# A change to a kernel

A Trainium2 kernel in raw Bass for eight cores. Each change is traced through the code before it is run; then its result is given, and at the end why.

## The inputs

From the reference program:

~~~python
kernel_name = 'mk_early_fusion_d1_tok_img1024_r4_94bd29'
~~~

The reference program's inputs, by name, type and shape, before any split over the cores:

~~~text
x: float32 [32, 3, 96, 96]
txt: float32 [32, 32, 256]
L0_tok_W: float32 [256, 768]
L0_tok_b: float32 [256]
L0_tok_pos_embd: float32 [1, 36, 256]
L0_attn_Wqkv: float32 [768, 256]
L0_attn_Wg: float32 [16, 256]
L0_attn_bg: float32 [16]
L0_attn_Wb: float32 [16, 256]
L0_attn_bb: float32 [16]
L0_attn_Wout: float32 [256, 256]
L0_ffn_router_w: float32 [256, 8]
L0_ffn_w1: float32 [8, 256, 256]
L0_ffn_w2: float32 [8, 256, 256]
L0_ffn_shared_gate_up: float32 [256, 512]
L0_ffn_shared_down: float32 [256, 256]
L0_ffn_shared_gate_w: float32 [256, 1]
~~~

## The kernel

This version passes the check below. Parts that the changes do not touch are left out, as marked.

~~~python
from contextlib import ExitStack
import concourse.bass as bass
from concourse import mybir
F32 = mybir.dt.float32
I32 = mybir.dt.int32
U32 = mybir.dt.uint32
ALU = mybir.AluOpType
ACT = mybir.ActivationFunctionType
AX = mybir.AxisListType
P = 128
CORES = 8
B_ALL = 32
B = B_ALL // CORES
D = 256
KD = D // P
H, DH = 16, 16
PATCHES, TXT = 36, 32
T = PATCHES + TXT
PD = 768
KP = PD // P
E = 8
# ... lines 22 to 24 left out
STEPS = (PATCHES, TXT)
TILES = len(STEPS)
# ... lines 27 to 34 stand in the diff
ROWS = DH // HALVES
LANES = B * H
assert HALVES * LANES == P
QUAD = H * HALVES
QUADS = P // QUAD
# ... lines 40 to 49 left out
NORMS_AT = ((0, STEPS[0]), (2 * STEPS[0], 2 * STEPS[0] + STEPS[1]))
NORMS = 2 * sum(STEPS)
FIRST_NORMS = STEPS[0]
NORM_BANK = (6, 4)
# ... lines 54 to 60 stand in the diff
PIECES = 3
PIECE = KP // PIECES
UNITS = E + 2
UP_BANKS = 3
# ... lines 65 to 71 left out
LAST_BANKS = (1, 2, 3, 4)
# ... lines 73 to 75 left out
CELL_BANK = {(0, 0): 6, (0, 1): 1, (0, 2): 2, (1, 0): 5, (1, 1): 6}
CELL_GROUPS = tuple(CELL_BANK)
# ... lines 78 to 83 stand in the diff
    a, b = GROUPS[i][grp]
    return min(b, a + CELL_MOST)
# ... lines 86 to 90 left out
SUM_END = tuple(g[-1][1] for g in SUMS)
SUM0 = (0, len(SUMS[0]))
READS = 3
OLAST0 = (0, CHUNKS[0] - SUM_END[0])
# ... lines 95 to 105 stand in the diff
def fused_block(nc, patches, txt, consts, w_patch, w_qkvg, w_out, w_router, w_up, w_down, w_shared_up,
                w_shared_down, outs):
    with ExitStack() as ctx:
        def sb(name, shape, dt=F32):
            return ctx.enter_context(nc.sbuf_tensor(name, shape, dt))
        def per_tile(name, shape_of, dt=F32):
            return [sb(f"{name}{i}", shape_of(i), dt) for i in range(TILES)]
        def sem(name):
            return ctx.enter_context(nc.semaphore(name))
        cst = sb("cst", [P, CONSTS])
# ... lines 116 to 118 left out
        wq_room = sb("wq_room", [P, KD * (3 * D + 2 * QUAD)])
# ... lines 120 to 122 left out
        wu = sb("wu", [P, E, KD, F])
        wd = sb("wd", [P, E, KD, D])
        wsu = sb("wsu", [P, KD, 2 * F])
        wsd = sb("wsd", [P, KD, D])
        mean_w = sb("mean_w", [P, P])
# ... lines 128 to 134 stand in the diff
        sq = per_tile("sq", lambda i: [P, KD, TOK[i]])
        vare = per_tile("vare", lambda i: [SUB[i], PARTS[i]])
# ... lines 137 to 161 stand in the diff
        query_norms = [inv[:, NORMS_AT[i][1]:NORMS_AT[i][1] + STEPS[i]] for i in range(TILES)]
        beta_v = per_tile("beta_v", lambda i: [P, STEPS[i]])
# ... lines 164 to 175 left out
        S = sb("S", [P, sum(CHUNKS), ROWS, DH])
# ... lines 177 to 198 left out
        cb = wq_room[:, 0:(E + 1) * TOK[0]].rearrange("p (t e) -> p e t", e=E + 1)
        hs = [room[:, 0:(E + 1) * KD * TOK[i]].rearrange("p (e k t) -> p e k t", e=E + 1, k=KD)
# ... lines 201 to 209 stand in the diff
        def stats(phase, i):
            return bank[5 if (phase, i) == (0, 1) else 0]
        def kk_sums(i):
            return bank[PAIR_BANK[i]][:, PAIRS_AT[i]:PAIRS_AT[i] + CHUNKS[i] * KK]
        def qk_sums(i):
            return bank[QK_BANK[i]][:, 0:CHUNKS[i] * QK]
        def cell_operands(i, grp):
            a, b = GROUPS[i][grp][0], cell_end(i, grp)
            at = (b - a) * C * DH
            keys, ends = (bank[CELL_BANK[i, grp]][:, n * at:(n + 1) * at] for n in range(2))
# ... lines 220 to 225 stand in the diff
            sem(n) for n in ("ld_const", "ld_wk", "ld_wvg", "ld_wq", "ld_txt", "ld_out", "ld_router",
                             "ld_up", "ld_down", "ld_shared"))
# ... lines 228 to 244 stand in the diff
         pool_kend, pool_gq, pool_qdec, pool_read, pool_hw) = (
            sem(n) for n in ("pool_const", "pool_rstd", "pool_kkp", "pool_qkp", "pool_gam", "pool_beta", "pool_xv",
                             "pool_xk", "pool_solve", "pool_X", "pool_kend", "pool_gq", "pool_qdec", "pool_read",
                             "pool_hw"))
        (dve_const, dve_h, dve_xc, dve_vare, dve_x2, dve_kkp, dve_n2, dve_z, dve_newton, dve_beta, dve_gi, dve_bgi,
         dve_first, dve_A, dve_xk, dve_solve, dve_X, dve_PQ, dve_prod, dve_w, dve_terms, dve_S, dve_o,
         dve_h1, dve_lg, dve_z9, dve_route, dve_comb, dve_hprod, dve_hw, dve_out, dve_scaled, dve_acc) = (
            sem(n) for n in ("dve_const", "dve_h", "dve_xc", "dve_vare", "dve_x2", "dve_kkp", "dve_n2", "dve_z",
# ... lines 253 to 257 left out
        def norm_no(phase, i):
            return phase * TILES + i
# ... lines 260 to 266 stand in the diff
                   .then_inc(keys_done, 1)
            def product(s):
                left = C - 1 - s
                if s == 0:
                    eng.wait_ge(dve_A, (i + 1) * (C - 1))
                    eng.wait_ge(keys_done, at + 1)
                    eng.wait_ge(pool_xv, group_no(i, grp) + 1)
                if at or s:
                    eng.wait_ge(done, at * (C - 1) + s)
                shape = [P, b - a, left, ROWS + DH]
# ... lines 277 to 279 left out
            def subtract(s):
                left = C - 1 - s
                eng.wait_ge(product_done, at * (C - 1) + s + 1)
                eng.tensor_tensor(X[i][:, a:b, s + 1:C], X[i][:, a:b, s + 1:C], room[:, 0:b - a, 0:left],
                                  ALU.subtract).then_inc(done, 1)
            return [keys] + [part for s in range(C - 1) for part in (lambda s=s: product(s), lambda s=s: subtract(s))]
        def key_products(eng, i, done):
            eng.wait_ge(act_k, i + 1)
            k = k_s[i].rearrange("p b k (n c) -> p (b k) n c", c=C)
            out = kk_prod[i][:].rearrange("p b k n s -> p (b k) n s")
            for c in range(1, C):
                at = c * (c - 1) // 2
                eng.tensor_tensor(out[:, :, :, at:at + c],
                                  k[:, :, :, c:c + 1].to_broadcast([P, B * KD, CHUNKS[i], c]), k[:, :, :, 0:c],
                                  ALU.mult).then_inc(done, 1)
        @block.sync
        def _(sp):
            for n in range(PIECES):
                at = slice(n * PIECE, (n + 1) * PIECE)
                sp.dma_start(xin[:, at], patches[:, at]).then_inc(ld_patch[n], 16)
# ... lines 300 to 338 stand in the diff
            sp.dma_start(wsu[:], w_shared_up).then_inc(ld_shared, 16)
            sp.dma_start(wsd[:], w_shared_down).then_inc(ld_shared, 16)
            sp.dma_start(wd[:], w_down).then_inc(ld_down, 16)
# ... lines 342 to 349 stand in the diff
                else:
                    sp.wait_ge(dve_acc, E + 1)
                sp.dma_start(outs[i], out_s[i][:]).then_inc(out_stored[i], 16)
            for i in range(TILES):
                sp.wait_ge(out_stored[i], 16)
        @block.tensor
        def _(pe):
            def matmuls(dst, pairs, done=None):
                for n, (l, r) in enumerate(pairs):
                    mm = pe.matmul(dst, l, r, start=(n == 0), stop=(n == len(pairs) - 1))
                if done is not None:
                    mm.then_inc(done, 1)
            def means(phase, i):
                src = (h, h1)[phase][i]
# ... lines 364 to 386 left out
            def by_lane(dst, pairs_of, done):
                for b in range(B):
                    matmuls(dst[b * QUAD:(b + 1) * QUAD], pairs_of(b), done if b == B - 1 else None)
            def lane_deviations(i):
                t, s = STEPS[i], SUB[i]
                def of(col):
                    def pairs(b):
                        part, first = divmod(b * t, s)
                        return [(col[:, part:part + 1].to_broadcast([s, QUAD]), ident[0:s, first:first + t])]
                    return pairs
# ... lines 397 to 399 left out
                by_lane(bank[RSTD_BANK[i]][:, t:2 * t], of(vare[i]), None)
                pe.wait_ge(pool_rstd, i + 1)
# ... lines 402 to 409 stand in the diff
                        [(wq[:, d, first:first + P], xc[i][:, d, :]) for d in range(KD)],
                        (pe_q, pe_k, pe_v)[m] if blk == KD - 1 else None)
            def gates(i):
                t = STEPS[i]
# ... lines 414 to 417 left out
                for m in range(2):
                    first = 3 * D + m * QUAD
                    by_lane(bank[GATE_BANK[i]][:, m * t:(m + 1) * t],
# ... lines 421 to 427 stand in the diff
                    pe.wait_ge(dve_A, C - 1)
                head_sums(kk_sums(i), lambda b, blk: kk_prod[i][:, b, blk].rearrange("p n s -> p (n s)"), pe_kk)
            def first_key_norms():
                pe.wait_ge(act_ksq, 1)
                head_sums(bank[NORM_BANK[0]][:, 0:FIRST_NORMS], lambda b, blk: k_sq[0][:, b, blk], pe_n2)
            def other_norms(i, m, done=None):
                pe.wait_ge((act_ksq, act_qsq)[m], i + 1)
                if i == 0:
                    pe.wait_ge(act_guard, 1)
                at = NORMS_AT[i][m] - FIRST_NORMS
                head_sums(bank[NORM_BANK[1]][:, at:at + STEPS[i]], lambda b, blk: (k_sq, q_sq)[m][i][:, b, blk], done)
            def query_products(i):
                pe.wait_ge(pool_qkp, (i + 1) * C)
                if i == 0:
                    pe.wait_ge(dve_vare, TILES)
# ... lines 443 to 455 left out
            def heads_turned(i):
# ... lines 457 to 459 left out
                rows = o_lane[i][:].rearrange("p (q r) t -> p q r t", r=QUADS)
                for b in range(B):
                    for r in range(QUADS):
                        mm = pe.matmul(by_turn[r * QUAD:(r + 1) * QUAD, :, b], ident[:, b * QUAD:(b + 1) * QUAD],
# ... lines 464 to 474 left out
            def router(i):
# ... lines 476 to 481 left out
                for part in range(PARTS[i]):
                    at = LOGITS + part * 16
# ... lines 484 to 486 left out
            def up(i, u, dst, x):
# ... lines 488 to 492 left out
                for f in range(KD):
                    cols = slice(f * P, (f + 1) * P)
                    shared = slice((u - E) * F + f * P, (u - E) * F + (f + 1) * P)
                    matmuls(dst[:, f * t:(f + 1) * t],
                            [(wu[:, u, d, cols] if u < E else wsu[:, d, shared], x[:, d, :]) for d in range(KD)],
                            pe_up if f == KD - 1 else None)
# ... lines 499 to 505 stand in the diff
                        pe.wait_ge(dve_scaled, old + 1)
                    else:
# ... lines 508 to 513 left out
            def down(n):
                e, t = FIRST_DOWN[n], TOK[0]
                if n == 0:
                    pe.wait_ge(ld_down, 16)
                    pe.wait_ge(dve_PQ, TILES * C)
# ... lines 519 to 523 left out
                for blk in range(KD):
                    cols = slice(blk * P, (blk + 1) * P)
                    for f in range(KD):
                        mm = pe.matmul(bank[5 + blk][:, 0:t], wd[:, e, f, cols] if e < E else wsd[:, f, cols],
# ... lines 528 to 571 left out
            for n in range(PIECES):
                pe.wait_ge(ld_patch[n], 16)
                pe.wait_ge(ld_wpatch[n], 32 if n == PIECES - 1 else 16)
                for blk in range(KD):
                    for k in range(n * PIECE, (n + 1) * PIECE):
                        mm = pe.matmul(bank[(7, 6)[blk]][:, 0:TOK[0]], wp[:, k, blk * P:(blk + 1) * P], xin[:, k, :],
                                       start=(k == 0), stop=(k == KP - 1))
                    if n == PIECES - 1:
                        mm.then_inc(pe_patch, 1)
# ... lines 581 to 585 left out
            for blk in range(KD):
                project(0, 2, blk)
            lane_deviations(0)
# ... lines 589 to 594 stand in the diff
            other_norms(0, 1)
            variances(0, 1)
            for blk in range(KD):
                project(1, 1, blk)
# ... lines 599 to 601 left out
            gates(1)
            other_norms(1, 0)
            for blk in range(KD):
# ... lines 605 to 614 stand in the diff
            heads_turned(0)
            warm(WARM_TURN)
# ... lines 617 to 655 left out
        def _(act):
            act.preload_act_table_set("silu_and_others")
            for n in range(PIECES):
                at = slice(n * PIECE, min((n + 1) * PIECE, KP - 1))
# ... lines 660 to 670 left out
            def lane_deviations(i):
# ... lines 672 to 676 left out
                act.activation(copies, sums[:, t:2 * t].unsqueeze(1).to_broadcast([P, i + 1, t]), ACT.Copy,
                               scale=EPS_N2).then_inc(act_guard, 1)
            def roots():
                act.wait_ge(dve_newton, NEWTON + 1)
                act.activation(inv[:, FIRST_NORMS:NORMS], newt[:, FIRST_NORMS:NORMS], ACT.Sqrt).then_inc(act_root, 1)
            def projected(dst, at, i, ready, done):
                act.wait_ge(ready, i + 1)
                act.activation(dst[i].rearrange("p b k t -> p k b t"), by_batch(at, i), ACT.Copy).then_inc(done, 1)
            def keys(i):
                projected(k_s, 2, i, pe_k, act_k)
                act.activation(k_sq[i][:].rearrange("p b k t -> p k b t"), by_batch(2, i), ACT.Square)\
                   .then_inc(act_ksq, 1)
            def queries(i):
                projected(q_s, 1, i, pe_q, act_q)
# ... lines 691 to 697 stand in the diff
                for m in range(2):
                    act.activation(gate_t[i][:, m], gate_z[i][:, m], ACT.Tanh, scale=0.5, bias=half_gate[:, m:m + 1])\
                       .then_inc(act_tanh, 1)
                act.wait_ge(act_tanh, 2 * (i + 1))
                act.activation(gate[i][:], gate_t[i][:], ACT.Copy, scale=0.5, bias=0.5).then_inc(act_gate, 1)
# ... lines 703 to 710 left out
            def negated_values(i, c):
# ... lines 712 to 719 left out
                act.activation(prod[:, :, :, DH], X[i][:, c, :, 0:ROWS].rearrange("p c r -> p r c"), ACT.Copy,
                               scale=-1.0).then_inc(act_neg, 1)
            def cells(i, grp):
# ... lines 723 to 726 left out
                else:
                    act.wait_ge(pool_X, (POOL_SOLVES.index((i, grp)) + 1) * (C - 1))
                act.wait_ge(pool_kend, group_no(i, grp) + 1)
                if grp or i:
                    act.wait_ge(dve_PQ, (i + 1) * C)
                if (i, grp) == (1, 1):
                    act.wait_ge(dve_terms, GROUPS[0][0][1])
                act.activation(ends, kend[i][:, a:b], ACT.Copy).then_inc(act_cells, 1)
                act.activation(keys, X[i][:, a:b, :, ROWS:], ACT.Copy).then_inc(act_cells, 1)
            def sums(i, n):
                a, b = SUMS[i][n]
                act.wait_ge(pe_sums, SUM0[i] + n + 1)
                act.activation(o_lane[i][:, :, a * C:b * C].rearrange("p r (n c) -> p n r c", c=C),
                               bank[4][:, 0:(b - a) * ROWS * C].rearrange("p (n r c) -> p n r c", r=ROWS, c=C),
                               ACT.Copy).then_inc(act_sums, 1)
            def heads_turned(i):
                act.wait_ge(pe_turned, i + 1)
                act.activation(o_heads[i][:], bank[4][:, 0:TURNS * TOK[i]].rearrange("p (q t) -> p q t", q=TURNS),
                               ACT.Copy).then_inc(act_turned, 1)
            def hidden(e):
                if e < EARLY[0]:
                    act.wait_ge(dve_scaled, e + 1)
                    src = hs[0][:, e]
                else:
                    act.wait_ge(pe_up, e + 1)
                    src = blocks(1 + e % UP_BANKS, 0)
                act.activation(hs[0][:, e], src, ACT.Silu).then_inc(act_hs, 1)
            def last_hidden(e):
                n = LAST_UP.index(e)
                if e < EARLY[1]:
                    act.wait_ge(dve_scaled, EARLY[0] + e + 1)
                    src = hs[1][:, e]
                else:
                    act.wait_ge(pe_up, UNITS + n + 1)
                    src = blocks(LAST_BANKS[n % len(LAST_BANKS)], 1)
                act.activation(hs[1][:, e], src, ACT.Silu).then_inc(act_hs, 1)
            def last_tokens_turned():
                act.wait_ge(pe_h1, 1)
                act.activation(out_s[1][:], bank[7][0:TOK[1], 0:D], ACT.Copy).then_inc(act_h1, 1)
# ... lines 766 to 769 left out
            keys(0)
# ... lines 771 to 776 stand in the diff
            values(1)
# ... lines 778 to 783 stand in the diff
            act.preload_act_table_set("silu_and_others")
            for c in range(CHUNKS[0]):
                if c:
                    negated_values(0, c)
# ... lines 788 to 793 stand in the diff
            todo = [lambda: heads_turned(0), lambda: squares(1, 0), lambda: deviations(0), lambda: hidden(0), lambda: hidden(1),
# ... lines 795 to 812 left out
                last_hidden(e)
# ... lines 814 to 820 stand in the diff
            pool.wait_ge(pool_const, POOL_CLEARED)
# ... lines 822 to 826 left out
            def query_products(i):
                pool.wait_ge(act_k, i + 1)
                pool.wait_ge(act_q, i + 1)
                q, k = (ap[i].rearrange("p b k (n c) -> p (b k) n c", c=C) for ap in (q_s, k_s))
                out = qk_prod[i][:].rearrange("p b k n s -> p (b k) n s")
                for c in range(C):
                    at = c * (c + 1) // 2
# ... lines 834 to 840 left out
            def by_dim(ap):
# ... lines 842 to 844 left out
            def decays(i):
                n = CHUNKS[i]
                alpha = gate[i][:, 0].rearrange("p (n c) -> p n c", c=C)
                pool.memset(gam[i][:].rearrange("p n c m -> p n (c m)")[:, :, 1:C * (C + 1):C + 2], 1.0)\
                    .then_inc(pool_const, 1)
                pool.wait_ge(act_gate, i + 1)
                pool.wait_ge(pool_const, POOL_CLEARED + i + 1)
                pool.tensor_copy(gam[i][:, :, 0, 0], alpha[:, :, 0]).then_inc(pool_gam, 1)
                for c in range(1, C):
                    pool.wait_ge(pool_gam, i * C + c)
                    pool.tensor_tensor(gam[i][:, :, c, 0:c + 1], gam[i][:, :, c - 1, 0:c + 1],
                                       alpha[:, :, c:c + 1].to_broadcast([P, n, c + 1]), ALU.mult).then_inc(pool_gam, 1)
            def value_weights(i):
                pool.wait_ge(act_gate, i + 1)
# ... lines 859 to 872 stand in the diff
                inv_q = query_norms[i].rearrange("p (n c) -> p n c", c=C)
                pool.wait_ge(dve_newton, QUERIES_END[i])
                pool.tensor_tensor(first_q[i][:], gam[i][:, :, :, 0], inv_q, ALU.mult).then_inc(pool_gq, 1)
                pool.wait_ge(dve_gi, i + 1)
# ... lines 877 to 883 stand in the diff
                g = CHUNK0[i] + c
                grp = group_of(i, c)
                if i:
                    if c < SUM_END[0]:
                        pool.wait_ge(pe_sums, next(n + 1 for n, (a, b) in enumerate(SUMS[0]) if a <= c < b))
                    else:
                        pool.wait_ge(dve_o, c - SUM_END[0] + 1)
                if g == 0:
                    for first in (0, DH // 2):
                        pool.memset(read[:, 0, first:first + DH // 2], 0.0).then_inc(pool_read, 1)
# ... lines 894 to 961 left out
        def _(dve):
            dve.memset(mean_w[:], 1.0 / D).then_inc(dve_const, 1)
            dve.memset(terms[:, :, :, C], 0.0).then_inc(dve_S, 1)
# ... lines 965 to 970 stand in the diff
                    dve.wait_ge(pe_patch, blk + 1)
                    ins = dve.scalar_tensor_tensor(
                        h[0][:, blk].rearrange("p (b t) -> p b t", b=B),
                        bank[(7, 6)[blk]][:, 0:TOK[0]].rearrange("p (b t) -> p b t", b=B),
# ... lines 975 to 977 left out
            def centred(phase, i):
                t = TOK[i]
                dve.wait_ge(pe_mean, norm_no(phase, i) + 1)
# ... lines 981 to 983 left out
            def variance(phase, i):
                dve.wait_ge(pe_var, norm_no(phase, i) + 1)
# ... lines 986 to 999 left out
            def guarded(turn):
                width = (FIRST_NORMS, NORMS - FIRST_NORMS)[turn]
                at = turn * FIRST_NORMS
# ... lines 1003 to 1040 left out
            def couplings(i):
# ... lines 1042 to 1060 left out
                def with_products():
                    dve.wait_ge(dve_bgi, i + 1)
                    dve.wait_ge(pe_kk, i + 1)
                    for c in range(1, C):
                        at = c * (c - 1) // 2
# ... lines 1066 to 1068 left out
            def query_couplings(i):
                qk = qk_sums(i).rearrange("p (n s) -> p n s", s=QK)
                def couple(c):
                    at = c * (c + 1) // 2
# ... lines 1073 to 1083 left out
            def chunk(i, c, fill):
                g = CHUNK0[i] + c
                shape = [P, ROWS, C, DH]
# ... lines 1087 to 1097 left out
                in_bank = CELL_FROM[i, grp] <= n < CELL_MOST
# ... lines 1099 to 1106 left out
                else:
# ... lines 1108 to 1112 left out
                    dve.wait_ge(act_neg, g)
                    dve.tensor_reduce(W[i][:, c], prod[:], AX.X, ALU.add, negate=True).then_inc(dve_w, 1)
                    fill()
                fill()
                if g == sum(CHUNKS) - 1:
# ... lines 1118 to 1126 stand in the diff
                                  ends.unsqueeze(1).to_broadcast(shape), ALU.mult)\
                   .then_inc(dve_terms, 1)
# ... lines 1129 to 1134 left out
            def residual(i):
                dve.wait_ge(pe_wout, i + 1)
                dve.tensor_tensor(h1[i][:], blocks(7, i), h[i][:], ALU.add).then_inc(dve_h1, 1)
            ROUTE = [11 + 2 * n for n in PARTS]
            def routing(i):
                s, n, r = SUB[i], PARTS[i], sum(ROUTE[:i])
                shape = [s, n, E]
# ... lines 1142 to 1190 left out
            def shared_product(i):
                if i == 0:
                    count, src = UNITS, bank[1 + (E + 1) % UP_BANKS]
                    dve.wait_ge(act_hs, E + 1)
                else:
                    n = LAST_UP.index(E + 1)
                    count, src = UNITS + n + 1, bank[LAST_BANKS[n % len(LAST_BANKS)]]
# ... lines 1198 to 1201 left out
            def weighted(e):
# ... lines 1203 to 1206 left out
                dve.wait_ge(comb_in, 16)
                dve.tensor_tensor(hs[0][:, e], hprod[0][:] if e == E else hs[0][:, e],
                                  cb[:, e].unsqueeze(1).to_broadcast([P, KD, TOK[0]]), ALU.mult).then_inc(dve_hw, 1)
            def final():
                t = TOK[0]
                dve.wait_ge(pe_down, 1)
                for blk in range(KD):
                    ins = dve.tensor_tensor(out_s[0][:, blk], bank[5 + blk][:, 0:t], h1[0][:, blk], ALU.add)
                ins.then_inc(dve_out, 1)
            def scaled(i, e):
# ... lines 1217 to 1224 stand in the diff
                dve.wait_ge(pe_up, count)
                dve.wait_ge(act_rstd, i + 1)
                dve.tensor_tensor(hs[i][:, e], blocks(at, i),
                                  rstd_all[i][:].unsqueeze(1).to_broadcast([P, KD, TOK[i]]), ALU.mult)\
                   .then_inc(dve_scaled, 1)
            def added(n):
                e = LAST_DOWN[n]
                dve.wait_ge(pe_last_down, n + 1)
                if n == 0:
                    dve.wait_ge(act_h1, 1)
                    dve.wait_ge(dve_comb, TILES)
# ... lines 1236 to 1301 left out
def kernel(x, txt, L0_tok_W, L0_tok_b, L0_tok_pos_embd, L0_attn_Wqkv, L0_attn_Wg, L0_attn_bg, L0_attn_Wb, L0_attn_bb,
           L0_attn_Wout, L0_ffn_router_w, L0_ffn_w1, L0_ffn_w2, L0_ffn_shared_gate_up, L0_ffn_shared_down,
           L0_ffn_shared_gate_w):
    import numpy as np
    import concourse.bacc as bacc
    from concourse.bass_utils import run_bass_kernel_spmd
    def a(v):
# ... lines 1309 to 1330 stand in the diff
        "w_down": a(L0_ffn_w2).reshape(E, KD, P, D).transpose(2, 0, 1, 3),
        "w_shared_up": blocked(L0_ffn_shared_gate_up),
        "w_shared_down": blocked(L0_ffn_shared_down),
# ... lines 1334 to 1349 left out
    return np.concatenate([image, text.reshape(B_ALL, TXT, D)], axis=1)
~~~

## The check

Each version is built for the chip and then run in the instruction-level simulator with its race detector on. The run must end, and the outputs must be finite and agree with the reference within bounds. A version can fail by a data race, a semaphore race, a deadlock, NaN or inf, wrong values, a read of memory that it has not written, or a refusal by the build. The simulator fills memory that was never written with NaN and refuses most reads of bytes that still belong to an earlier tile. The race detector takes semaphore waits and drains, with what follows from them, as order. Queue order serves between TensorE's matmuls and transposes, except in the row-tile case below; on another engine it does not order a compute instruction's write after an earlier compute instruction's read, whatever the distance. It also counts as data races, when nothing orders them, two engines on one PSUM bank and 32-partition quadrant, reads included; two matmuls from different row tiles of one tiling mode into one bank and quadrant; and two Pool instructions in which different Q7 cores both read or both write the same 16 partitions, the cores being counted from each operand's start partition. A wait on an engine's compute instruction covers its earlier compute instructions. Most reads of SBUF or PSUM bytes last written under another tensor's name are refused, padding included.

## Change 1, to the kernel above

~~~diff
--- before.py
+++ after.py
@@ -27,8 +27,7 @@
 TOK = tuple(B * s for s in STEPS)
 TOK_MAX = max(TOK)
 PARTS = tuple(-(-t // P) for t in TOK)
-LINE = 16
-PADDED = tuple(-(-s // LINE) * LINE for s in STEPS)
+DIMS = DH // KD
 SUB = tuple(t // n for t, n in zip(TOK, PARTS))
 C = 4
 HALVES = 2
@@ -54,7 +53,7 @@
 LOGITS_BANK = (7, 0)
 C_BIAS, C_POS = 0, KD
 C_HEADS = C_POS + KD * PATCHES
-C_IDENT = C_HEADS + KD * QUAD
+C_IDENT = C_HEADS + QUAD
 C_IOTA = C_IDENT + P
 C_GATE = C_IOTA + E
 CONSTS = C_GATE + 2
@@ -78,6 +77,10 @@
 CELL_FROM = {(0, 0): 0, (0, 1): 0, (0, 2): 0, (1, 0): 0, (1, 1): 1}
 CELL_MOST = 512 // (2 * C * DH)
 CELLS_AT = {(0, 2): (0, 1), (0, 5): (0, 2), (0, 8): (1, 0), (1, 3): (1, 1)}
+LANE_DIMS = (((0, 6), (6, DIMS)), ((0, DIMS),))
+LANES_DONE = tuple(sum(len(p) for p in LANE_DIMS[:i + 1]) for i in range(TILES))
+KEY_BANK, QUERY_BANK, VALUE_BANK = ((1, 3), (3,)), ((1, 2), (1,)), 3
+TAIL_AT = (KD * STEPS[0] * QUADS, 0)
 def group_no(i, grp):
     return sum(len(g) for g in GROUPS[:i]) + grp
 def cell_end(i, grp):
@@ -95,11 +98,12 @@
 WARM = 9
 WARM_SUMS, WARM_OUT, WARM_TURN, WARM_NORM = 14, 14, 3, 5
 POOL_AHEAD = 1
+LANES_PLAN = (0, 3, 2, 0, 0, 0, 0, 0, 0)
 PREPARE_PLAN = (1, 3, 3, 2, 2, 2, 1, 1, 2)
 ACT_PLAN = (1, 1, 1, 3, 4, 2, 1, 1)
 POOL_PLAN = (2, 3, 1, 0, 0, 1, 0, 0)
 FILL_FROM = 3
-POOL_CLEARED = 2 + 2 * TILES
+POOL_CLEARED = 1 + 2 * TILES
 POOL_WEIGHTS = 4
 WEIGHTS_AT = ((6, 3), (6, 4), (7, 0))
 OUTPUTS_AT = {4: (6, 1)}
@@ -128,7 +132,8 @@
         half_gate = sb("half_gate", [P, 2])
         minus_half = sb("minus_half", [P, max(PARTS)])
         ident = cst[:, C_IDENT:C_IDENT + P]
-        heads_of = cst[:, C_HEADS:C_IDENT].rearrange("p (k h) -> p k h", k=KD)
+        heads_of = cst[:, C_HEADS:C_IDENT]
+        dims_of = sb("dims_of", [P, DIMS, QUAD])
         h = per_tile("h", lambda i: [P, KD, TOK[i]])
         h1 = per_tile("h1", lambda i: [P, KD, TOK[i]])
         xc = per_tile("xc", lambda i: [P, KD, TOK[i]])
@@ -137,25 +142,19 @@
         rstd = per_tile("rstd", lambda i: [SUB[i], PARTS[i]])
         rstd_all = per_tile("rstd_all", lambda i: [P, TOK[i]])
         x2 = per_tile("x2", lambda i: [P, KD, TOK[i]])
-        heads_room = sb("heads_room", [P, KD * B * 3 * sum(PADDED) + KD * 2 * sum(TOK)])
-        def stored_heads(n, i):
-            at = KD * B * (n * PADDED[i] + (3 * PADDED[0] if i else 0))
-            return heads_room[:, at:at + KD * B * PADDED[i]].rearrange("p (b k t) -> p b k t", b=B, k=KD)
-        def squared_heads(n, i):
-            at = KD * B * 3 * sum(PADDED) + KD * (n * TOK[i] + (2 * TOK[0] if i else 0))
-            return heads_room[:, at:at + KD * TOK[i]].rearrange("p (b k t) -> p b k t", b=B, k=KD)
-        q_rows, k_rows, v_rows = ([stored_heads(n, i) for i in range(TILES)] for n in range(3))
-        q_s, k_s, v_s = ([ap[i][:, :, :, 0:STEPS[i]] for i in range(TILES)] for ap in (q_rows, k_rows, v_rows))
-        q_sq, k_sq = ([squared_heads(n, i) for i in range(TILES)] for n in range(2))
-        row_pads = heads_room[:, 0:KD * B * 3 * PADDED[0]].rearrange("p (x t) -> p x t", t=PADDED[0])[:, :, STEPS[0]:]
+        heads_room = sb("heads_room", [P, max((E + 1) * KD * TOK[0], 5 * KD * sum(TOK))])
+        def heads(n, i, order="p (b k t) -> p b k t"):
+            at = KD * (n * TOK[i] + (5 * TOK[0] if i else 0))
+            return heads_room[:, at:at + KD * TOK[i]].rearrange(order, b=B, k=KD)
+        q_s, k_s, q_sq, k_sq = ([heads(n, i) for i in range(TILES)] for n in range(4))
+        v_s = [heads(4, i, "p (k b t) -> p k b t") for i in range(TILES)]
         kk_prod = per_tile("kk_prod", lambda i: [P, B, KD, CHUNKS[i], KK])
         qk_prod = per_tile("qk_prod", lambda i: [P, B, KD, CHUNKS[i], QK])
         rstd_l = per_tile("rstd_l", lambda i: [P, STEPS[i]])
         guard_l = sb("guard_l", [P, STEPS[0] + 2 * STEPS[1]])
         gate_z, gate_t, gate = (per_tile(n, lambda i: [P, 2, STEPS[i]]) for n in ("gate_z", "gate_t", "gate"))
-        k_lanes, q_lanes = (per_tile(n, lambda i: [P, DH, PADDED[i]]) for n in ("kin", "qin"))
-        v_lanes = per_tile("vin", lambda i: [P, ROWS, PADDED[i]])
-        kin, qin, vin = ([tile[i][:, :, 0:STEPS[i]] for i in range(TILES)] for tile in (k_lanes, q_lanes, v_lanes))
+        kin, qin = (per_tile(n, lambda i: [P, DH, STEPS[i]]) for n in ("kin", "qin"))
+        vin = per_tile("vin", lambda i: [P, ROWS, STEPS[i]])
         n2, inv, newt = (sb(n, [P, NORMS]) for n in ("n2", "inv", "newt"))
         bits = sb("bits", [P, FIRST_NORMS], I32)
         key_norms = [inv[:, NORMS_AT[i][0]:NORMS_AT[i][0] + STEPS[i]] for i in range(TILES)]
@@ -201,9 +200,6 @@
               for i, room in enumerate((heads_room, patch_room))]
         hprod = per_tile("hprod", lambda i: [P, KD, TOK[i]])
         out_s = [sb("out_s0", [P, KD, TOK[0]]), sb("out_s1", [TOK[1], D])]
-        def dram(name, shape_of):
-            return [nc.dram_tensor(f"{name}{i}", shape_of(i), F32).ap() for i in range(TILES)]
-        q_d, k_d, v_d = (dram(n, lambda i: [B, H, DH, PADDED[i]]) for n in ("q_d", "k_d", "v_d"))
         comb_d = nc.dram_tensor("comb_d", [TOK[0], E + 1], F32).ap()
         bank = [ctx.enter_context(nc.psum_tensor(f"bank{n}", [P, 512], F32)) for n in range(8)]
         VAR, RSTD, LOGITS = TOK_MAX, 256, 400
@@ -220,6 +216,12 @@
             return (keys.rearrange("p (n c j) -> p n c j", c=C, j=DH), ends.rearrange("p (n j c) -> p n j c", j=DH, c=C))
         def blocks(n, i):
             return bank[n][:, 0:KD * TOK[i]].rearrange("p (k t) -> p k t", k=KD)
+        def lane_block(n, i, part):
+            a, b = LANE_DIMS[i][part]
+            at = TAIL_AT[i] if part and n == VALUE_BANK else 0
+            return bank[n][:, at:at + KD * (b - a) * STEPS[i]].rearrange("p (k j t) -> p k j t", k=KD, j=b - a)
+        def value_block(i):
+            return bank[VALUE_BANK][:, 0:KD * QUADS * STEPS[i]].rearrange("p (k r t) -> p k r t", k=KD, r=QUADS)
         def by_batch(n, i):
             return bank[n][:, 0:KD * TOK[i]].rearrange("p (k b t) -> p k b t", k=KD, b=B)
         (ld_const, ld_wk, ld_wvg, ld_wq, ld_txt, ld_out, ld_router, ld_up, ld_down, ld_shared) = (
@@ -228,17 +230,16 @@
         comb_stored, comb_in = sem("comb_stored"), sem("comb_in")
         ld_patch = [sem(f"ld_patch{n}") for n in range(PIECES)]
         ld_wpatch = [sem(f"ld_wpatch{n}") for n in range(PIECES)]
-        (k_stored, q_stored, v_stored, k_in, q_in, v_in, out_stored) = (
-            [sem(f"{n}{i}") for i in range(TILES)]
-            for n in ("k_stored", "q_stored", "v_stored", "k_in", "q_in", "v_in", "out_stored"))
-        (pe_patch, pe_mean, pe_var, pe_rstd, pe_k, pe_q, pe_gate, pe_v, pe_n2, pe_kk, pe_qk, pe_lane_rstd, pe_sums, pe_turned, pe_wout,
+        out_stored = [sem(f"out_stored{i}") for i in range(TILES)]
+        (pe_patch, pe_mean, pe_var, pe_rstd, pe_k, pe_q, pe_gate, pe_v, pe_klanes, pe_vlanes, pe_qlanes, pe_n2, pe_kk, pe_qk, pe_lane_rstd, pe_sums, pe_turned, pe_wout,
          pe_router, pe_up, pe_down, pe_last_down, pe_h1) = (
-            sem(n) for n in ("pe_patch", "pe_mean", "pe_var", "pe_rstd", "pe_k", "pe_q", "pe_gate", "pe_v", "pe_n2",
+            sem(n) for n in ("pe_patch", "pe_mean", "pe_var", "pe_rstd", "pe_k", "pe_q", "pe_gate", "pe_v", "pe_klanes", "pe_vlanes",
+                             "pe_qlanes", "pe_n2",
                              "pe_kk", "pe_qk", "pe_lane_rstd", "pe_sums", "pe_turned", "pe_wout", "pe_router", "pe_up", "pe_down",
                              "pe_last_down", "pe_h1"))
-        (act_sq, act_rstd, act_k, act_q, act_v, act_ksq, act_qsq, act_lane_rstd, act_guard, act_cells, act_root, act_tanh, act_gate, act_neg,
+        (act_sq, act_rstd, act_k, act_q, act_v, k_in, v_in, q_in, act_ksq, act_qsq, act_lane_rstd, act_guard, act_cells, act_root, act_tanh, act_gate, act_neg,
          act_decay, act_sums, act_turned, act_t9, act_hs, act_h1) = (
-            sem(n) for n in ("act_sq", "act_rstd", "act_k", "act_q", "act_v", "act_ksq", "act_qsq", "act_lane_rstd",
+            sem(n) for n in ("act_sq", "act_rstd", "act_k", "act_q", "act_v", "k_in", "v_in", "q_in", "act_ksq", "act_qsq", "act_lane_rstd",
                              "act_guard", "act_cells", "act_root", "act_tanh", "act_gate", "act_neg", "act_decay", "act_sums", "act_turned", "act_t9",
                              "act_hs", "act_h1"))
         (pool_const, pool_rstd, pool_kkp, pool_qkp, pool_gam, pool_beta, pool_xv, pool_xk, pool_solve, pool_X,
@@ -260,7 +261,7 @@
         def solves(eng, i, grp, at, keys_done, product_done, done, room):
             a, b = GROUPS[i][grp]
             def keys():
-                eng.wait_ge(k_in[i], 16)
+                eng.wait_ge(k_in, LANES_DONE[i])
                 eng.wait_ge(dve_first, i + 1)
                 eng.tensor_tensor(X[i][:, a:b, :, ROWS:], kin[i].rearrange("p j (n c) -> p n c j", c=C)[:, a:b],
                                   first_k[i][:, a:b].unsqueeze(3).to_broadcast([P, b - a, C, DH]), ALU.mult)\
@@ -300,39 +301,7 @@
             sp.dma_start(wp[:, KP - 1:], w_patch[:, KP - 1:]).then_inc(ld_wpatch[PIECES - 1], 16)
             sp.dma_start(wq[:, :, D:2 * D], w_qkvg[:, :, D:2 * D]).then_inc(ld_wk, 16)
             sp.dma_start(h[1][:], txt).then_inc(ld_txt, 16)
-            def store(i, of, dst, ready, stored):
-                sp.wait_ge(ready, i + 1)
-                if i == 0:
-                    sp.wait_ge(pool_const, POOL_CLEARED)
-                sp.dma_start(dst.rearrange("b (k h) j t -> (h j) b k t", k=KD), of[:]).then_inc(stored, 16)
-            def fetch(dst, src, stored, loaded):
-                sp.wait_ge(stored, 16)
-                sp.dma_start(dst, src).then_inc(loaded, 16)
-            def fetch_keys(dst, src, stored, loaded):
-                rows = src.rearrange("b h j t -> (b h) (j t)").unsqueeze(1)
-                fetch(dst.rearrange("p j t -> p (j t)"),
-                      rows.to_broadcast([LANES, HALVES, rows.shape[2]]), stored, loaded)
-            def store_keys(i):
-                store(i, k_rows[i], k_d[i], act_k, k_stored[i])
-            def store_values(i):
-                store(i, v_rows[i], v_d[i], act_v, v_stored[i])
-            def store_queries(i):
-                store(i, q_rows[i], q_d[i], act_q, q_stored[i])
-            def fetch_values(i):
-                fetch(v_lanes[i][:].rearrange("p x t -> p (x t)"),
-                      v_d[i].rearrange("b h (g r) t -> (b h g) (r t)", g=HALVES), v_stored[i], v_in[i])
-            store_keys(0)
-            store_values(0)
-            fetch_keys(k_lanes[0][:], k_d[0], k_stored[0], k_in[0])
-            fetch_values(0)
-            store_queries(0)
-            store_keys(1)
-            fetch_keys(q_lanes[0][:], q_d[0], q_stored[0], q_in[0])
-            store_values(1)
-            fetch_keys(k_lanes[1][:], k_d[1], k_stored[1], k_in[1])
-            fetch_values(1)
-            store_queries(1)
-            fetch_keys(q_lanes[1][:], q_d[1], q_stored[1], q_in[1])
+            sp.wait_ge(pe_qk, TILES)
             sp.dma_start(wo[:], w_out).then_inc(ld_out, 16)
             sp.dma_start(wr[:], w_router).then_inc(ld_router, 16)
             sp.dma_start(wu[:], w_up).then_inc(ld_up, 16)
@@ -342,8 +311,9 @@
             sp.wait_ge(dve_comb, 1)
             sp.dma_start(comb_d.rearrange("(n s) e -> s n e", n=PARTS[0]), comb[0][:]).then_inc(comb_stored, 16)
             sp.wait_ge(pe_v, TILES)
-            fetch(wq_room[:, 0:(E + 1) * TOK[0]], comb_d.rearrange("t e -> (t e)").unsqueeze(0)
-                  .to_broadcast([P, (E + 1) * TOK[0]]), comb_stored, comb_in)
+            sp.wait_ge(comb_stored, 16)
+            sp.dma_start(wq_room[:, 0:(E + 1) * TOK[0]], comb_d.rearrange("t e -> (t e)").unsqueeze(0)
+                         .to_broadcast([P, (E + 1) * TOK[0]])).then_inc(comb_in, 16)
             for i in range(TILES):
                 if i == 0:
                     sp.wait_ge(dve_out, 1)
@@ -402,8 +372,12 @@
                 by_lane(bank[RSTD_BANK[i]][:, 0:t], of(rstd[i]), pe_lane_rstd)
             def project(i, m, blk):
                 t, first = TOK[i], m * D + blk * P
+                if i == 0 and m == 0 and blk == 0:
+                    pe.wait_ge(k_in, 1)
                 if i >= 1 and blk == 0:
-                    pe.wait_ge((act_qsq, act_ksq, act_v)[m], i)
+                    pe.wait_ge((act_qsq, act_ksq, v_in)[m], i)
+                    if m == 2:
+                        pe.wait_ge(k_in, LANES_DONE[0])
                 if i == 0 and blk == 0:
                     pe.wait_ge((ld_wq, ld_wk, ld_wvg)[m], 16)
                 matmuls(bank[1 + m][:, blk * t:(blk + 1) * t],
@@ -421,7 +395,42 @@
                             lambda b: [(wq[:, d, first:first + QUAD], xc[i][:, d, b * t:(b + 1) * t])
                                        for d in range(KD)], pe_gate if m else None)
             def head_sums(dst, of, done):
-                by_lane(dst, lambda b: [(heads_of[:, blk, :], of(b, blk)) for blk in range(KD)], done)
+                by_lane(dst, lambda b: [(heads_of, of(b, blk)) for blk in range(KD)], done)
+            def key_lanes(i, part):
+                if i == 0 and part == 0:
+                    pe.wait_ge(act_k, 1)
+                    pe.wait_ge(dve_const, 3)
+                elif i == 0:
+                    pe.wait_ge(act_v, 1)
+                else:
+                    pe.wait_ge(act_k, TILES)
+                    pe.wait_ge(v_in, TILES)
+                dims_by_lane(i, part, KEY_BANK, k_s[i], pe_klanes)
+            def query_lanes(i, part):
+                if i == 0 and part == 0:
+                    pe.wait_ge(act_qsq, TILES)
+                elif i == 0:
+                    pe.wait_ge(act_ksq, TILES)
+                else:
+                    pe.wait_ge(act_q, TILES)
+                    pe.wait_ge(q_in, 1)
+                dims_by_lane(i, part, QUERY_BANK, q_s[i], pe_qlanes)
+            def dims_by_lane(i, part, banks, of, done):
+                a, b = LANE_DIMS[i][part]
+                to = lane_block(banks[i][part], i, part)
+                for j in range(a, b):
+                    for batch in range(B):
+                        mm = pe.matmul(to[batch * QUAD:(batch + 1) * QUAD, :, j - a], dims_of[:, j], of[:, batch],
+                                       start=True, stop=True)
+                mm.then_inc(done, 1)
+            def value_lanes(i):
+                pe.wait_ge(act_v, i + 1)
+                to = value_block(i)
+                for b in range(B):
+                    for r in range(QUADS):
+                        mm = pe.matmul(to[b * QUAD:(b + 1) * QUAD, :, r], ident[:, r * QUAD:(r + 1) * QUAD],
+                                       v_s[i][:, :, b], start=True, stop=True)
+                mm.then_inc(pe_vlanes, 1)
             def key_products(i):
                 pe.wait_ge((dve_kkp, pool_kkp)[i], C - 1)
                 if i == 1:
@@ -499,7 +508,7 @@
             def first_up(u):
                 if u < UP_BANKS:
                     pe.wait_ge(dve_terms, CHUNKS[0])
-                    pe.wait_ge((act_qsq, act_ksq, act_v)[u], TILES)
+                    pe.wait_ge((q_in, q_in, k_in)[u], LANES_DONE[1])
                 else:
                     old = u - UP_BANKS
                     if old < EARLY[0]:
@@ -589,6 +598,9 @@
             first_key_norms()
             gates(0)
             key_products(0)
+            key_lanes(0, 0)
+            key_lanes(0, 1)
+            value_lanes(0)
             means(0, 1)
             for blk in range(KD):
                 project(0, 0, blk)
@@ -605,10 +617,16 @@
                 project(1, 0, blk)
             other_norms(1, 1, pe_n2)
             key_products(1)
+            value_lanes(1)
             query_products(0)
+            query_lanes(0, 0)
+            query_lanes(0, 1)
+            key_lanes(1, 0)
             query_products(1)
+            query_lanes(1, 0)
             pe.wait_ge(dve_PQ, C)
             output_sums(0, 0)
+            pe.wait_ge(k_in, LANES_DONE[1])
             warm(WARM_SUMS)
             output_sums(0, 1)
             warm(WARM_OUT)
@@ -691,7 +709,23 @@
                 act.activation(q_sq[i][:].rearrange("p b k t -> p k b t"), by_batch(1, i), ACT.Square)\
                    .then_inc(act_qsq, 1)
             def values(i):
-                projected(v_s, 3, i, pe_v, act_v)
+                act.wait_ge(pe_v, i + 1)
+                act.activation(v_s[i], by_batch(VALUE_BANK, i), ACT.Copy).then_inc(act_v, 1)
+            def lanes(dst, i, part, banks, ready, done):
+                act.wait_ge(ready, (i and LANES_DONE[i - 1]) + part + 1)
+                by_dim = dst[i][:].rearrange("p (k j) t -> p k j t", k=KD)
+                act.activation(by_dim[:, :, slice(*LANE_DIMS[i][part])], lane_block(banks[i][part], i, part), ACT.Copy)\
+                   .then_inc(done, 1)
+            def key_lanes(i, part):
+                if part:
+                    act.wait_ge(pe_vlanes, 1)
+                lanes(kin, i, part, KEY_BANK, pe_klanes, k_in)
+            def query_lanes(i, part):
+                lanes(qin, i, part, QUERY_BANK, pe_qlanes, q_in)
+            def value_lanes(i):
+                act.wait_ge(pe_vlanes, i + 1)
+                act.activation(vin[i][:].rearrange("p (k r) t -> p k r t", k=KD), value_block(i), ACT.Copy)\
+                   .then_inc(v_in, 1)
             def gates(i):
                 act.wait_ge(dve_z, i + 1)
                 act.wait_ge(dve_const, 2)
@@ -771,6 +805,9 @@
             values(0)
             lane_deviations(0)
             gates(0)
+            key_lanes(0, 0)
+            key_lanes(0, 1)
+            value_lanes(0)
             queries(0)
             squares(0, 1)
             keys(1)
@@ -778,6 +815,8 @@
             lane_deviations(1)
             gates(1)
             queries(1)
+            late = [lambda: value_lanes(1), lambda: query_lanes(0, 0), lambda: query_lanes(0, 1), lambda: key_lanes(1, 0),
+                    lambda: query_lanes(1, 0)]
             cells(0, 0)
             act.preload_act_table_set("sqrt_and_others")
             roots()
@@ -788,6 +827,8 @@
                     decay(0, c)
                 if (0, c) in CELLS_AT:
                     cells(*CELLS_AT[0, c])
+                for _ in range(LANES_PLAN[c]):
+                    late.pop(0)()
                 if c == SUMS[0][0][1] + 2:
                     sums(0, 0)
             sums(0, 1)
@@ -814,7 +855,6 @@
         @block.gpsimd
         def _(pool):
             pool.memset(minus_half[:], -0.5).then_inc(pool_const, 1)
-            pool.memset(row_pads, 0.0).then_inc(pool_const, 1)
             for i in range(TILES):
                 pool.memset(gam[i][:], 0.0).then_inc(pool_const, 1)
                 pool.memset(PQ[i][:], 0.0).then_inc(pool_const, 1)
@@ -859,14 +899,14 @@
                 pool.tensor_tensor(beta_v[i][:], gate[i][:, 1], rstd_l[i][:], ALU.mult).then_inc(pool_beta, 1)
             def values(i, grp):
                 a, b = GROUPS[i][grp]
-                pool.wait_ge(v_in[i], 16)
+                pool.wait_ge(v_in, i + 1)
                 pool.wait_ge(pool_beta, i + 1)
                 pool.tensor_tensor(X[i][:, a:b, :, 0:ROWS], by_chunk(vin[i])[:, a:b],
                                    wide(beta_v[i][:].rearrange("p (n c) -> p n c", c=C)[:, a:b], ROWS), ALU.mult)\
                     .then_inc(pool_xv, 1)
             def last_keys(i, grp):
                 a, b = GROUPS[i][grp]
-                pool.wait_ge(k_in[i], 16)
+                pool.wait_ge(k_in, LANES_DONE[i])
                 pool.wait_ge(dve_gi, i + 1)
                 pool.tensor_tensor(kend[i][:, a:b], by_dim(kin[i])[:, a:b], over_dims(gi[i][:, a:b, C - 1]), ALU.mult).then_inc(pool_kend, 1)
             def query_decays(i):
@@ -877,7 +917,7 @@
                 pool.tensor_tensor(gq[i][:], gi[i][:], wide(inv_q, C), ALU.mult).then_inc(pool_gq, 1)
             def queries(i, grp):
                 a, b = GROUPS[i][grp]
-                pool.wait_ge(q_in[i], 16)
+                pool.wait_ge(q_in, LANES_DONE[i])
                 pool.wait_ge(pool_gq, 2 * i + 1)
                 pool.tensor_tensor(qdec[i][:, a:b], by_dim(qin[i])[:, a:b], over_dims(first_q[i][:, a:b]), ALU.mult).then_inc(pool_qdec, 1)
             def read_out(i, c):
@@ -965,6 +1005,9 @@
             dve.wait_ge(ld_const, 16)
             dve.tensor_scalar(half_gate[:], cst[:, C_GATE:C_GATE + 2], 0.5, None, ALU.mult)\
                .then_inc(dve_const, 1)
+            dve.tensor_copy(dims_of[:].rearrange("p j (h g) -> p j h g", g=HALVES),
+                            ident.rearrange("p (h j) -> p j h", j=DIMS).unsqueeze(3)
+                            .to_broadcast([P, DIMS, H, HALVES])).then_inc(dve_const, 1)
             def patch_tokens():
                 pos = cst[:, C_POS:C_HEADS].rearrange("p (k t) -> p k t", k=KD)
                 for blk in range(KD):
@@ -1118,9 +1161,9 @@
                     return
                 dve.wait_ge(dve_w, g + 1)
                 if first:
-                    if in_bank:
+                    if g == 0:
                         dve.wait_ge(act_cells, cells_done + 2)
-                    else:
+                    elif not in_bank:
                         dve.wait_ge(pool_kend, group_no(i, grp) + 1)
                 shape = [P, ROWS, DH, C]
                 dve.tensor_tensor(terms[:, :, :, 0:C], W[i][:, c].unsqueeze(2).to_broadcast(shape),
@@ -1217,8 +1260,7 @@
                 if i == 0:
                     count, at = e + 1, 1 + e % UP_BANKS
                     if e == 0:
-                        for stored in (q_stored, k_stored, v_stored):
-                            dve.wait_ge(stored[TILES - 1], 16)
+                        dve.wait_ge(pe_qlanes, LANES_DONE[1])
                 else:
                     n = LAST_UP.index(e)
                     count, at = UNITS + n + 1, LAST_BANKS[n % len(LAST_BANKS)]
@@ -1309,22 +1351,24 @@
         return np.asarray(v)
     def blocked(w):
         return a(w).reshape(-1, P, w.shape[-1]).transpose(1, 0, 2)
-    head = np.arange(D).reshape(KD, P).T // DH
     lane_head = np.arange(P) % QUAD // HALVES
     consts = np.zeros((P, CONSTS), np.float32)
     consts[:, C_BIAS:C_POS] = a(L0_tok_b).reshape(KD, P).T
     consts[:, C_POS:C_HEADS] = a(L0_tok_pos_embd)[0].reshape(PATCHES, KD, P).transpose(2, 1, 0).reshape(P, -1)
-    consts[:, C_HEADS:C_IDENT] = (head[:, :, None] == lane_head[0:QUAD]).reshape(P, -1)
+    consts[:, C_HEADS:C_IDENT] = (np.arange(P) // DIMS)[:, None] == lane_head[0:QUAD]
     consts[:, C_IDENT:C_IOTA] = np.eye(P, dtype=np.float32)
     consts[:, C_IOTA:C_GATE] = np.arange(E, dtype=np.float32)
     consts[:, C_GATE] = a(L0_attn_bg)[lane_head]
     consts[:, C_GATE + 1] = a(L0_attn_bb)[lane_head]
     w_turned = a(L0_attn_Wout).T.reshape(H, HALVES, TURNS, QUADS, D).transpose(3, 0, 1, 2, 4).reshape(P, TURNS, D)
+    w_q, w_k, w_v = a(L0_attn_Wqkv).reshape(3, D, D)
+    by_dim = [w.reshape(H, KD, DIMS, D).transpose(1, 0, 2, 3).reshape(D, D) for w in (w_q, w_k)]
+    by_row = w_v.reshape(H, HALVES, ROWS, D).transpose(2, 0, 1, 3).reshape(D, D)
     gates = [a(w)[lane_head[0:QUAD]] for w in (L0_attn_Wg, L0_attn_Wb)]
     shared = {
         "consts": consts,
         "w_patch": blocked(a(L0_tok_W).T),
-        "w_qkvg": blocked(np.concatenate([a(L0_attn_Wqkv), *gates]).T),
+        "w_qkvg": blocked(np.concatenate([*by_dim, by_row, *gates]).T),
         "w_out": w_turned,
         "w_router": blocked(np.concatenate([a(L0_ffn_router_w), a(L0_ffn_shared_gate_w)], axis=1)),
         "w_up": a(L0_ffn_w1).reshape(E, KD, P, F).transpose(2, 0, 1, 3),
~~~

### Trace

1. The diff, hunk by hunk.
 - Constants: padding goes; `DIMS` = 16/2 = 8; `C_HEADS` shrinks to `QUAD` = 32 columns; `LANE_DIMS`, `LANES_DONE` = (2, 3), `KEY_BANK`, `QUERY_BANK`, `VALUE_BANK`, `TAIL_AT` = (288, 0) and `LANES_PLAN` appear; `POOL_CLEARED` drops to 5.
 - Tensors: `dims_of` is new; `heads_room` is re-cut; `kin`, `qin`, `vin` become plain tiles; the DRAM bounce tensors go.
 - PSUM views `lane_block` and `value_block` are added.
 - Semaphores: the store/load DMA semaphores go; `pe_klanes`, `pe_vlanes`, `pe_qlanes` come; `k_in`, `v_in`, `q_in` become single ACT counters.
 - SP: head stores and fetches go; a wait on `pe_qk` comes in front of the weights.
 - PE: lane matmuls are added, and `project` and `first_up` wait differently.
 - ACT: lane copies are added, five of them deferred through `late` and `LANES_PLAN`.
 - Pool: the pad memset goes and counts change.
 - DVE: `dims_of` is built, one `act_cells` wait is narrowed, and the `scaled` wait is replaced.
 - Host: weight rows are permuted.

2. Arithmetic of the permutation. Query and key rows are ordered (k, h, j), so partition p of block k is h*8+j. `dims_of[p, j, (h g)]` is `ident[p, h*8+j]`, one exactly at that partition. The output row batch*32 + h*2 + g gets dim k*8+j, which `"p (k j) t -> p k j t"` stores in order. `heads_of` is p//8 against `lane_head[0:32]`, correct for both blocks. Values: row (4k+r)*32 + 2h + g lies in block k, partition 32r + 2h + g, and `ident[:, r*QUAD:(r+1)*QUAD]` selects it. The indices agree.

3. Sizes. Tile 0, part 0: 2*6*36 = 432 columns. Part 1 in bank 3: 288 + 2*2*36 = 432. Tile 1: 2*8*32 = 512, the whole bank. Value blocks take 288 and 256. Each fits 512 fp32. `heads_room` is max(2592, 2720) = 2720, and the last slice ends at 2*(4*128 + 720 + 128) = 2720.

4. Is `dims_of` written before PE reads it? The DVE copy is the third `dve_const` increment, and `key_lanes(0, 0)` has `pe.wait_ge(dve_const, 3)`. Its source `cst` is covered by `dve.wait_ge(ld_const, 16)`. Closed. `POOL_CLEARED` = 1 + 2*2 matches one memset fewer.

5. Is `hs[0]` written over live heads? `scaled(0, 0)` waits `pe_qlanes` >= 3, set by the last matmul of `query_lanes(1, 0)`. On PE that stands after every norm, product and lane read of the room, and the product matmuls had waited for the Pool and DVE products. That wait replaces the three DMA waits.

6. Does the narrowed `if g == 0:` lose an order? In `cells`, `ends` is copied before `keys`, so a wait for the keys also covers the ends. Chunks after the first read keys for their product; any wait there would be among the left-out lines 1099 to 1106, so this stays undecided.

7. Bank 3 early on. `key_lanes(0, 1)` waits `act_v` >= 1 and writes columns 288 to 431; `value_lanes(0)` writes 0 to 287. ACT's part 1 waits `pe_vlanes` >= 1, so it cannot read the bank beside PE. `project(1, 2)` waits `v_in` >= 1 and `k_in` >= 2. Bank 1: `project(0, 0, 0)` waits `k_in` >= 1 after `key_lanes(0, 0)`. These close.

8. Tile 1 keys: PE waits `act_k` >= 2 and `v_in` >= 2 before writing bank 3; ACT waits `pe_klanes` >= 3. `v_in` reaches 2 in the ACT loop's c = 1, where `LANES_PLAN[1]` = 3 pops `value_lanes(1)`, `query_lanes(0, 0)` and `query_lanes(0, 1)`. No printed wait in that chain needs a later ACT item, so no cycle shows.

9. Query lanes and bank 1. PE's `query_lanes(0, 0)` writes bank 1 after `act_qsq` >= 2; ACT reads it at c = 1 and raises `q_in` to 1. PE's `query_lanes(1, 0)` waits `act_q` >= 2 and `q_in` >= 1, then writes all 512 columns of bank 1 on all four quadrants. Who else uses bank 1 now? `CELL_BANK` has `(0, 1): 1`, and `CELLS_AT` has `(0, 2): (0, 1)`.

10. The ACT loop at c = 2, in issue order: `cells(*CELLS_AT[0, c])` is `cells(0, 1)` and writes `ends` and `keys` into bank 1 from column 0; then `for _ in range(LANES_PLAN[c])` pops two items, `key_lanes(1, 0)` and `query_lanes(1, 0)`. So ACT writes cells into bank 1 before it reads tile 1's query lanes out of the same bank.

11. Does a wait order the two writers? The printed waits of `cells(0, 1)` are on a solve, on `pool_kend` and on `dve_PQ` >= 4. The `dve_PQ` wait reaches back to tile 0's query products, which PE issues before `query_lanes(1, 0)`; it says nothing of the later matmuls. On PE's side, `q_in` >= 1 comes from c = 1, before `cells(0, 1)`. `query_products(1)` waits for Pool products, and `pool.wait_ge(act_q, i + 1)` depends on `queries(1)`, issued before the loop. No printed wait connects the pair either way. Lines 723 to 726 are left out, but the visible `else` shows that the solve branch is among them.

12. Could some hidden order make it harmless? If PE writes first, the cells overwrite query lanes that ACT has not yet copied. If the cells come first, the 512-column matmul output replaces them before DVE is done with group 1, since ACT's `negated_values` for later chunks are issued after the lane copy, which itself waits `pe_qlanes` >= 3. Neither order keeps both. The Trainium skill's PSUM page has a TensorE write and a ScalarE write on one bank and quadrant collide, with no arbitration.

13. Bank 2 for comparison: `query_lanes(0, 1)` is copied out at c = 1 and `cells(0, 2)` is written at c = 5, on the same ACT queue after a wait on PE's matmul. That pair is ordered; bank 1 is not.

14. Weighing: step 6 rests on unseen lines. Step 11 holds on every schedule: PE's tile 1 query lanes and ACT's cells of group (0, 1) share bank 1 unordered. Wrong values would follow too, but the race detector should meet the unordered pair first. The forecast is a data race in PSUM.

Verdict before the run: it fails with a data race (chance of passing: 5 in 100).

### Result

The version failed with a data race.

~~~text
PsumBankConflict: PSUM bank conflict (core 0): Activation WRITE(bank1) and the earlier PE WRITE(bank1) both use PSUM bank 1, partitions 0-31, and nothing orders them: the earlier instruction is PE instruction #324 and engine Activation is only synchronized with PE instructions through #255.
Prior Instruction I-451 :  PE Matmult out=[dt.float32@bank1_set+224:[[512, 32], [256, 2], [1, 32]]] in=[dt.float32@heads_room_set+1440:[[2720, 128], [1, 64]], dt.float32@dims_of_set+224:[[256, 128], [1, 32]]] start_tensor_calc=True stop_tensor_calc=True tile_size=(128, 32) tile_position=(0, 0) 
Current Instruction I-931 : ACT Activation wait:S[dve_PQ]>=4 out=[dt.float32@bank1_set+192:[[512, 128], [1, 192]]] in=[dt.float32@kend0_set+192:[[576, 128], [1, 192]], 0, 1, 0] func=ActivationFunctionType.Copy  update:S[act_cells]++1
~~~

## Trying a fix

Step 11 found it: ACT I-931 writes bank 1 from column 192 for `cells(0, 1)`, while PE I-451, instruction #324 of `query_lanes(1, 0)`, is unordered; ACT knows PE through #255. Tile 1 queries need bank 2, with waits covering copies of both banks before reuse.

~~~diff
--- before.py
+++ after.py
@@ -80,5 +80,5 @@
 LANE_DIMS = (((0, 6), (6, DIMS)), ((0, DIMS),))
 LANES_DONE = tuple(sum(len(p) for p in LANE_DIMS[:i + 1]) for i in range(TILES))
-KEY_BANK, QUERY_BANK, VALUE_BANK = ((1, 3), (3,)), ((1, 2), (1,)), 3
+KEY_BANK, QUERY_BANK, VALUE_BANK = ((1, 3), (3,)), ((1, 2), (2,)), 3
 TAIL_AT = (KD * STEPS[0] * QUADS, 0)
 def group_no(i, grp):
@@ -414,5 +414,5 @@
                 else:
                     pe.wait_ge(act_q, TILES)
-                    pe.wait_ge(q_in, 1)
+                    pe.wait_ge(q_in, LANES_DONE[0])
                 dims_by_lane(i, part, QUERY_BANK, q_s[i], pe_qlanes)
             def dims_by_lane(i, part, banks, of, done):
@@ -764,4 +764,6 @@
                 if grp or i:
                     act.wait_ge(dve_PQ, (i + 1) * C)
+                if i == 0 and grp:
+                    act.wait_ge(q_in, (1, LANES_DONE[1])[grp - 1])
                 if (i, grp) == (1, 1):
                     act.wait_ge(dve_terms, GROUPS[0][0][1])
~~~

Bank 1 then holds only tile 0 query lanes before `cells(0, 1)`, and `q_in` >= 1 orders that copy. Bank 2 is free for tile 1 at `q_in` >= 2, reached at c = 1; its copy at c = 2 precedes `cells(0, 2)` at c = 5. No awaited count comes later in the same queue. The risks are hidden users of bank 2 and the narrowed DVE wait of step 6. Chance of passing: 82 in 100.

The patched version passed the check.

The run confirms that the patched order passes the simulator; the patched version was not run on a chip. The patch cures the fault: the lanes leave the bank of group (0, 1). PE's matmuls for tile 1's query lanes now wait for both tile 0 copies instead of the first alone. No run tested a hunk alone, and whether the wait for group (0, 2) repeats a longer chain lies in left-out lines.

## Why change 1 failed

A PSUM bank and quadrant need an order between every two engines that use them. The check also wants a wait between ACT's read of some bytes and ACT's own later write of the same bytes. Before the change the query lanes came through DRAM by DMA and never entered the bank. On a chip the later writer could destroy the other's data, and the Trainium skill's PSUM page has two such accesses at once collide, unarbitrated.

The trace in hindsight. Steps 9 to 11 decided it: the shared bank, the issue order at c = 2, and a `dve_PQ` wait that stops at tile 0's products. Step 13's reason is too weak: the wait on PE orders PE's write of bank 2, but the check does not let ACT's queue order the cells' write after ACT's own earlier read. No printed wait of `cells` in the failing version names `q_in`, and whether a longer chain gives that order lies in left-out lines. In the patched version `q_in` >= 3 orders the cells of group (0, 2) after both query copies out of bank 2. The recounted numbers hold: 432 and 512 columns, 2592 against 2720, `LANES_DONE` (2, 3). Step 11 rested partly on the left-out lines 723 to 726; the message settles them for this pair. Step 12's claim that the lanes would replace cells before DVE is done with them rests on the hidden body of `chunk` and was not run. Step 6's doubt about the narrowed `act_cells` wait is not settled by the failure; the patched version keeps that line and passes the simulator.

To carry over. When a change gives a PSUM bank a new tenant, list every other user of that bank and check, on each engine's queue, that the copy emptying the tenant is issued and waited for before the next writer of the tenant's columns.
